# Graph attention over edges sorted by source, with residual and normalisation

A Trainium2 kernel in raw Bass, and a series of changes to it. Each change is traced through the code, then its result is given.

The sort stage walks 808 units of 512 edges: the tensor engine counts and looks up each edge's rank base and forms its key, value and query features. The scalar engine copies the features into `recs`, the vector engine adds ranks and logits, and Pool scatters each record to its sorted row of `rec_dram`. A flag chooses between reading keys and values through a `WIN`-row window of `kv_dram` and gathering them row by row. The attend stage takes 98 blocks of 128 nodes, gathers `S0` = 56 consecutive records per node into `rec`, masks slots past `deg`, and forms a softmax with its maximum, the weighted sum, the residual and the normalised rows. Engines are ordered by counting semaphores, with eight slots for units, four for gathered records and two for most block buffers.

## The inputs

The reference program's inputs, by name, type and shape:

~~~text
x: float32 [12500, 64]
src: int32 [412500]
dst: int32 [412500]
edge_attr_18: float32 [412500, 18]
L0_gnn_qkv_w: float32 [64, 128]
L0_gnn_qkv_b: float32 [128]
L0_gnn_k_rpe_w: float32 [18, 32]
L0_gnn_k_rpe_b: float32 [32]
L0_gnn_q_rpe_w: float32 [18, 32]
L0_gnn_q_rpe_b: float32 [32]
L0_gnn_v_rpe_w: float32 [18, 64]
L0_gnn_v_rpe_b: float32 [64]
~~~

## The kernel

This version passes the check below. Parts that the changes do not touch are left out, as marked.

~~~python
import math
from contextlib import ExitStack
import numpy as np
import concourse.bass as bass
from concourse import mybir
F32 = mybir.dt.float32
BF16 = mybir.dt.bfloat16
I16 = mybir.dt.int16
I32 = mybir.dt.int32
ALU = mybir.AluOpType
ACT = mybir.ActivationFunctionType
AX = mybir.AxisListType
P = 128
N, E = 12500, 412500
DIM, H, D = 64, 4, 8
DH, VD = H * D, DIM // H
ATTR = 18
NB = math.ceil(N / P)
NN = NB * P
CT = 4
CE = CT * P
NU = 8
NS = 4
NCH = math.ceil(E / (CE * NU)) * NU
EP = NCH * CE
NT = NCH * CT
KV = DH + DIM
REC = KV + H
K0, V0 = H, H + DH
WP = 101
WG = NCH // WP
WIN = 96
K_ROWS = WIN + ATTR + 1
FEAT = KV + DH
BIG = 1.0e30
S0 = 56
SP = 16
SUM = 4
RB = 4
GN = 14
SX = 16
RROWS = EP + S0 + SX
XG = 7
assert WP * WG == NCH and NCH % NU == 0 and NB % (2 * XG) == 0 and NT % 32 == 0
def row_of(v):
    return v.rearrange("(a n) -> a n", a=1)
def gnn_kernel(nc, x, xT, src_lin, src_tiles, dst_lin, dst_tiles, attr, qkv_w, qkv_b, k_rpe_w, k_rpe_b,
               q_rpe_w, q_rpe_b, v_rpe_w, v_rpe_b, out):
    id_dram = nc.dram_tensor("id_dram", (NCH, 3, CE), I16, kind="Internal").ap()
    win_dram = nc.dram_tensor("win_dram", (NCH,), I32, kind="Internal").ap()
    over_dram = nc.dram_tensor("over_dram", (NCH,), F32, kind="Internal").ap()
    kv_dram = nc.dram_tensor("kv_dram", (NN, KV), F32, kind="Internal").ap()
    rec_dram = nc.dram_tensor("rec_dram", (RROWS, REC), F32, kind="Internal").ap()
    with ExitStack() as keep:
        def kept(name, shape, dt=F32):
            return keep.enter_context(nc.sbuf_tensor(name, shape, dt))
        T = dict(
            iota_row=kept("iota_row", [P, P], BF16),
            iota_f=kept("iota_f", [P, P]),
# ... lines 60 to 72 left out
        T["lo_f"] = digits.enter_context(nc.sbuf_tensor("lo_f", [P, NT], F32))
        T["hi_f"] = digits.enter_context(nc.sbuf_tensor("hi_f", [P, NT], F32))
        T["src_f"] = digits.enter_context(nc.sbuf_tensor("src_f", [P, NT], F32))
# ... lines 76 to 81 left out
def tables_stage(nc, T, xT, src_lin, src_tiles, dst_lin, qkv_w, qkv_b, k_rpe_w, k_rpe_b,
# ... lines 83 to 88 left out
    GT, PAIRS, NG = 16, 8, 2
    SIGNS = 6
    HPAIRS = (GT - SIGNS) // 2
    GROUPS = NT // GT
    NXG = NB // XG
    with ExitStack() as ctx:
        def sb(name, shape, dt=F32):
            return ctx.enter_context(nc.sbuf_tensor(name, shape, dt))
        def sem(name):
            return ctx.enter_context(nc.semaphore(name))
# ... lines 99 to 122 left out
        signs = sb("signs", [P, NB + 1])
        zeros = sb("zeros", [P, P], BF16)
        w_qkv = sb("w_qkv", [DIM + 1, 2 * DH + DIM])
        xt = [sb(f"xt{i}", [DIM + 1, XG * P]) for i in range(2)]
        spare = T["y"][:, :, :].rearrange("p b f -> p (b f)")
        kvt = [spare[:, i * XG * KV:(i + 1) * XG * KV].rearrange("p (b f) -> p b f", b=XG) for i in range(2)]
        tail = sb("tail", [S0 + SX, REC])
        ps_hist = ctx.enter_context(nc.psum_tensor("ps_hist", [P, 512], F32))
        ps_sign = ctx.enter_context(nc.psum_tensor("ps_sign", [P, 512], F32))
        ps_half = ctx.enter_context(nc.psum_tensor("ps_half", [P, 512], F32))
        ps_row = ctx.enter_context(nc.psum_tensor("ps_row", [P, 512], F32))
        ps_x = [ctx.enter_context(nc.psum_tensor(f"ps_x{i}", [P, 8, P], F32)) for i in range(2)]
        src_in, srcl_in, dst_in = sem("src_in"), sem("srcl_in"), sem("dst_in")
# ... lines 136 to 205 left out
        def _(pool):
            pool.iota(iota_i[:, :], pattern=[[1, P]], base=0, channel_multiplier=0).then_inc(iotas, 1)
            pool.iota(iota_pi[:, :], pattern=[[0, 1]], base=0, channel_multiplier=1).then_inc(iotas, 1)
            pool.memset(ident[:, :], 0.0).then_inc(diag, 1)
            pool.memset(later[:, :], 1.0).then_inc(diag, 1)
            pool.wait_ge(diag, 2)
            pool.affine_select(out=ident[:, :], in_=ident[:, :], compare_op=ALU.not_equal, fill=1.0,
                               base=0, pattern=[[-1, P]], channel_multiplier=1).then_inc(diag, 1)
            pool.affine_select(out=later[:, :], in_=later[:, :], compare_op=ALU.is_gt, fill=0.0,
                               base=0, pattern=[[1, P]], channel_multiplier=-1).then_inc(diag, 1)
            pool.memset(tail[:, :], 0.0).then_inc(tail_zero, 1)
            pool.wait_ge(diag, 4)
        @block.vector
        def _(dve):
            n = 0
            def step(ins):
                nonlocal n
                n += 1
                ins.then_inc(steps, 1)
                dve.wait_ge(steps, n)
# ... lines 226 to 234 left out
            dve.wait_ge(consts, 5)
            dve.tensor_single_scalar(cols_half[:, :], iota_f[:, 0:NB + 1], -0.5, ALU.add).then_inc(half_made, 1)
            step(dve.tensor_copy(value[:, :, :], iota_row[:, :].unsqueeze(2).broadcast_to((P, P, 2))))
            dve.wait_ge(src_in, 16)
# ... lines 239 to 246 left out
                def tiles(t, pairs, n):
                    return t[:, bass.ds(GT * g, 2 * pairs)].rearrange("p (k a t) -> p k a t", a=1, t=2).broadcast_to((P, pairs, n, 2))
# ... lines 249 to 253 left out
            FIRST = 12
            with dve.Fori(0, FIRST // NG) as it:
                for i in range(NG):
                    one_hots(NG * it + i, i)
            dve.wait_ge(dst_in, 32)
            step(dve.tensor_reduce(win_f[:, :], dst_l[:, :, :], AX.X, ALU.min))
            step(dve.tensor_single_scalar(win_f[:, :], win_f[:, :], float(NN - WIN), ALU.min))
            step(dve.tensor_reduce(over[:, :], dst_l[:, :, :], AX.X, ALU.max))
            dve.tensor_copy(win_i[:, :], win_f[:, :]).then_inc(win_made, 1)
            dve.tensor_sub(over[:, :], over[:, :], win_f[:, :]).then_inc(win_made, 1)
            for g in range(WG):
                dve.tensor_scalar(dst_loc[:, g, :], dst_l[:, g, :], win_f[:, g:g + 1], None,
                                  ALU.subtract).then_inc(loc_made, 1)
            dve.wait_ge(srcl_in, 32)
            dve.wait_ge(loc_made, WG)
# ... lines 269 to 372 left out
def sort_stage(nc, T, x, attr, dst_tiles, id_dram, kv_dram, rec_dram):
# ... lines 374 to 376 left out
    with ExitStack() as ctx:
        def sb(name, shape, dt=F32):
            return ctx.enter_context(nc.sbuf_tensor(name, shape, dt))
        def sem(name):
            return ctx.enter_context(nc.semaphore(name))
# ... lines 382 to 393 left out
        more_dram = nc.dram_tensor("more_dram", (NB,), I32, kind="Internal").ap()
# ... lines 395 to 407 left out
        def pb(name, shape):
            return ctx.enter_context(nc.psum_tensor(name, shape, F32))
        ps_const = ctx.enter_context(nc.psum_tensor("ps_const", [P, 8, P], BF16))
# ... lines 411 to 421 left out
        gathers = sem("kv_gathers")
        feats, kv_copied, dotted, filled, totalled = sem("feats"), sem("kv_copied"), sem("dotted"), sem("filled"), sem("totalled")
        counted, table_ready, looked, placed = sem("counted"), sem("table_ready"), sem("looked"), sem("placed")
        scattered = [sem(f"scattered{c}") for c in range(NU)]
        units_sent = sem("units_sent")
        LOADS = {False: 16 * 3, True: 16 * 2}
        HEAD = 2 * NU
        def steps(eng, step, head=True):
            for u in range(HEAD if head else 0):
                step(u, u % NU, u // NU)
            with eng.Fori(HEAD // NU, NCH // NU - 1) as it:
                for j in range(NU):
                    step(NU * it + j, j, it)
            for u in range(NCH - NU, NCH):
                step(u, u % NU, u // NU)
        def starts(u, n):
            return isinstance(u, int) and u < n
        def ends(u, n):
            return isinstance(u, int) and u >= NCH - n
        def slot(j, turn, back):
            return (j - back) % NU, turn + (j - back) // NU
        def load_loop(sp, general):
            if general:
                sp.dma_start(dst_i[:, :], dst_tiles).then_inc(dst_in, 16)
            def step(u, j, turn):
                if starts(u, NU):
                    sp.wait_ge(slots_set[j], 2)
                else:
                    sp.wait_ge(ranked, u - NU + 1)
                    sp.wait_ge(feats, u - NU + 1)
                at_u = bass.ds(u, 1)
                sp.dma_start(edge_in[j][WIN:WIN + ATTR, :].rearrange("a (j e) -> a j e", j=CT),
                             attr[at_u, :, :].rearrange("u (j a) e -> a (u j) e", j=CT)).then_inc(loaded[j], 16)
                sp.dma_start(ids_b[j][:, :, :], id_dram[at_u, :, :].partition_broadcast(P).rearrange("p a k e -> p (a k) e")).then_inc(loaded[j], 16)
                if not general:
                    w = sp.value_load(win_row[0:1, at_u], min_val=0, max_val=NN - WIN)
                    sp.dma_start(w_in[j][0:WIN, 0:KV], kv_dram[bass.ds(w, WIN), :]).then_inc(loaded[j], 16)
            steps(sp, step)
        def send_loop(pool, general):
            def gather(u, j, turn):
                pool.wait_ge(dst_hotT_made, u + 1)
                pool.sem_inc(gathers, 1)
                for m in range(CT):
                    pool.indirect_dma_start(kvg[j % NS][:, m, :], None, kv_dram,
                                            bass.IndirectOffsetOnAxis(dst_x[j][:, m:m + 1], 0)).then_inc(kv_got[j], 16)
            def send(u, j):
                pool.wait_ge(filled, u + 1)
                pool.wait_ge(totalled, u + 1)
                pool.sem_inc(units_sent, 1)
                for m in range(CT):
                    pool.indirect_dma_start(rec_dram[:, :], bass.IndirectOffsetOnAxis(place_i[j][:, m:m + 1], 0),
                                            recs[j][:, m, 0:REC], None).then_inc(scattered[j], 16)
            def step(u, j, turn):
                if general:
                    if not starts(u, NS):
                        pool.wait_ge(feats, u - NS + 1)
                    gather(u, j, turn)
                if not starts(u, LAG):
                    send(u - LAG, slot(j, turn, LAG)[0])
            LAG = 4
# ... lines 482 to 484 left out
            for j in range(NU):
                pool.wait_ge(scattered[j], 16 * CT * (NCH // NU))
        def vector_loop(dve, general):
            def at_dst(u, j):
                if general:
                    dve.tensor_copy(dst_x[j][:, :], dst_i[:, bass.ds(u * CT, CT)]).then_inc(dst_hotT_made, 1)
            def hots(u, j):
                tiles = bass.ds(u * CT, CT)
                dve.tensor_tensor(lo_hot[j][:, :, :], lo_f[:, tiles].unsqueeze(2).broadcast_to((P, CT, P)),
                                  ps_const[:, 0:1, :].broadcast_to((P, CT, P)), ALU.is_equal)
                dve.tensor_tensor(hi_hot[j][:, :, :], hi_f[:, tiles].unsqueeze(2).broadcast_to((P, CT, NB)),
                                  ps_const[:, 0:1, 0:NB].broadcast_to((P, CT, NB)), ALU.is_equal).then_inc(hots_made, 1)
            def ranks(u, j, turn):
                if not starts(u, NS):
                    dve.wait_ge(ranked, u - NS + 1)
                dve.wait_ge(loaded[j], LOADS[general] * turn + LOADS[general])
                for m in range(CT):
                    before, junk = P * (m + 1), P * (m * (m + 1) // 2)
                    last = dve.scalar_tensor_tensor(
                        matches[j % NS][:, junk:junk + before], ids_b[j][:, 1, 0:before], src_f[:, bass.ds(u * CT + m, 1)],
                        ps_const[:, CT - m:CT + 1, :].rearrange("p a e -> p (a e)"),
                        ALU.is_equal, ALU.mult, accum_out=rank[j][:, m:m + 1])
                last.then_inc(ranked, 1)
            def pick(u, j, m):
                if m == 0:
                    dve.wait_ge(looked, u + 1)
                ins = dve.tensor_tensor_reduce(
                    out=picked[j % NS][:, m, :], in0=hi_hot[j][:, m, :], in1=ps_look[j % NS][:, m, 0:NB], scale=1.0, scalar=0.0,
                    op0=ALU.mult, op1=ALU.add, accum_out=first[j][:, m:m + 1])
                if m == CT - 1:
                    ins.then_inc(placed, 1)
            def place(u, j):
                dve.wait_ge(kv_copied, u + 1)
                dve.wait_ge(placed, u + 1)
                dve.wait_ge(ranked, u + 1)
                dve.tensor_tensor(place_i[j][:, :], first[j][:, :], rank[j][:, :], ALU.add).then_inc(filled, 1)
                dve.tensor_tensor(qk[j % NS][:, :, :], recs[j][:, :, REC:REC + DH], recs[j][:, :, K0:V0], ALU.mult).then_inc(dotted, 1)
            def total(u, j):
                dve.wait_ge(dotted, u + 1)
                dve.tensor_reduce(recs[j][:, :, 0:H], qk[j % NS][:, :, :].rearrange("p j (h d) -> p j h d", h=H),
                                  AX.X, ALU.add).then_inc(totalled, 1)
            def picks(u, j):
                for m in range(CT):
                    pick(u, j, m)
            def prepare(u, j):
                at_dst(u, j)
                hots(u, j)
            def step(u, j, turn):
                at = lambda back: slot(j, turn, back)[0]
                if not ends(u, -2):
                    picks(u - 2, at(2))
                total(u - 3, at(3))
                if not ends(u, 2):
                    ranks(u + 2, *slot(j, turn, -2))
                if not ends(u, -2):
                    place(u - 2, at(2))
                if not ends(u, 2):
                    prepare(u + 2, at(-2))
            def head():
                prepare(0, 0)
                ranks(0, 0, 0)
                prepare(1, 1)
                at = lambda u: u % NU
                for u in range(HEAD - 4):
                    picks(u, at(u))
                    place(u, at(u))
                    total(u, at(u))
                    ranks(u + 1, at(u + 1), (u + 1) // NU)
                    prepare(u + 2, at(u + 2))
                u = HEAD - 4
                picks(u, at(u))
                ranks(u + 1, at(u + 1), (u + 1) // NU)
                place(u, at(u))
                for v in (u + 2, u + 3):
                    ranks(v, at(v), v // NU)
                    prepare(v, at(v))
                total(u, at(u))
                picks(u + 1, at(u + 1))
                for v in (u + 4, u + 5):
                    ranks(v, at(v), v // NU)
                    prepare(v, at(v))
                place(u + 1, at(u + 1))
            if general:
                dve.wait_ge(dst_in, 16)
            head()
            steps(dve, step, False)
            for u in range(NCH, NCH + 3):
                step(u, u % NU, u // NU)
        def tensor_loop(pe, general):
            def step(u, j, turn):
                pe.wait_ge(hots_made, u + 1)
                pe.wait_ge(table_ready, u + 1)
                for m in range(CT):
                    last = nc.tensor.matmul(ps_cnt[:, 0:NB], lo_hot[j][:, m, :], hi_hot[j][:, m, :], start=False, stop=False,
                                            skip_group_check=True)
                last.then_inc(counted, 1)
                pe.wait_ge(lo_hotT_made, u + 1)
                if not starts(u, NS):
                    pe.wait_ge(placed, u - NS + 1)
                elif u == 1:
                    pe.wait_ge(more_steps, 1)
                for m in range(CT):
                    last = nc.tensor.matmul(ps_look[j % NS][:, m, 0:NB], lo_hotT[j % NS][:, P * m:P * (m + 1)], free_rec[j % 2][:, :],
                                            start=True, stop=True)
                last.then_inc(looked, 1)
                pe.wait_ge(loaded[j], LOADS[general] * turn + LOADS[general])
                if general:
                    pe.wait_ge(kv_got[j], 16 * CT * turn + 16 * CT)
                else:
                    pe.wait_ge(dst_hotT_made, u + 1)
                if not starts(u, 2):
                    pe.wait_ge(kv_copied, u - 1)
                for m in range(CT):
                    tile = slice(P * m, P * (m + 1))
                    if general:
                        nc.tensor.matmul(ps_feat[j % 2][:, m, :], edge_in[j][WIN:K_ROWS, tile], w_in[j][WIN:K_ROWS, :],
                                         start=True, stop=False)
                        last = nc.tensor.matmul(ps_feat[j % 2][:, m, 0:KV], ident[:, :], kvg[j % NS][:, m, :], start=False, stop=True)
                    else:
                        last = nc.tensor.matmul(ps_feat[j % 2][:, m, :], edge_in[j][0:K_ROWS, tile], w_in[j][0:K_ROWS, :],
                                                start=True, stop=True)
                last.then_inc(feats, 1)
            steps(pe, step)
        def scalar_loop(act, general):
            def records(u, j, turn):
                act.wait_ge(feats, u + 1)
                if not starts(u, NU):
                    act.wait_ge(scattered[j], 16 * CT * turn)
                act.activation(recs[j][:, :, K0:REC + DH], ps_feat[j % 2][:, :, :], ACT.Copy).then_inc(kv_copied, 1)
            def offsets(u, j, turn):
                act.wait_ge(loaded[j], LOADS[general] * turn + LOADS[general])
                if not starts(u, NS):
                    act.wait_ge(looked, u - NS + 1)
                act.activation(lo_hotT[j % NS][:, :], ids_b[j][:, 0, :], ACT.Abs, bias=minus_p[:, 0:1]).then_inc(lo_off, 1)
                if not general:
                    act.activation(edge_in[j][0:WIN, :], ids_b[j][0:WIN, 2, :], ACT.Abs, bias=minus_p[0:WIN, 0:1]).then_inc(dst_off, 1)
            def turned(u, j):
                act.wait_ge(lo_off, u + 1)
                act.activation(lo_hotT[j % NS][:, :], lo_hotT[j % NS][:, :], ACT.Relu, scale=-1.0, bias=one[:, 0:1]).then_inc(lo_hotT_made, 1)
                if not general:
                    act.wait_ge(dst_off, u + 1)
                    act.activation(edge_in[j][0:WIN, :], edge_in[j][0:WIN, :], ACT.Relu, scale=-1.0,
                                   bias=one[0:WIN, 0:1]).then_inc(dst_hotT_made, 1)
            def step(u, j, turn):
                ahead, ahead_turn = slot(j, turn, -2)
                soon = starts(u, 3)
                if not ends(u, 2) and not soon:
                    offsets(u + 2, ahead, ahead_turn)
                act.wait_ge(counted, u + 1)
                act.activation(free_rec[(j + 1) % 2][:, :], ps_cnt[:, 0:NB], ACT.Copy).then_inc(table_ready, 1)
                if soon:
                    records(u, j, turn)
                    offsets(u + 2, ahead, ahead_turn)
                if not ends(u, 2):
                    turned(u + 2, ahead)
                if not starts(u, 4):
                    before, before_turn = slot(j, turn, 1)
                    records(u - 1, before, before_turn)
            for u in range(2):
                offsets(u, u, 0)
                turned(u, u)
            steps(act, step)
            records(NCH - 1, (NCH - 1) % NU, NCH // NU - 1)
        def both_ways(eng, loop):
            general = eng.value_load(flag[0:1, 0:1], min_val=0, max_val=1)
            with eng.If(general < 1):
                loop(eng, False)
            with eng.Else():
                loop(eng, True)
        block = ctx.enter_context(nc.Block())
        @block.sync
        def _(sp):
            both_ways(sp, load_loop)
            sp.wait_ge(more_made, 1)
            sp.dma_start(more_dram.rearrange("(b a) -> b a", a=1), more_i[:, :]).then_inc(more_out, 16)
            sp.dma_start(y[:, :, :], x.rearrange("(b p) f -> p b f", p=P)).then_inc(last_in, 16)
            sp.wait_ge(more_out, 16)
            sp.dma_start(more[:, :], row_of(more_dram)).then_inc(last_in, 16)
            sp.wait_ge(last_in, 32)
        @block.gpsimd
        def _(pool):
            for c in range(1, NU):
                pool.memset(edge_in[c][WIN:P, :], 1.0).then_inc(slots_set[c], 1)
                pool.wait_ge(slots_set[c], 1)
                pool.tensor_copy(w_in[c][:, :], w_attr[:, :]).then_inc(slots_set[c], 1)
                pool.wait_ge(slots_set[c], 2)
            both_ways(pool, send_loop)
        @block.vector
        def _(dve):
            dve.memset(edge_in[0][WIN:P, :], 1.0).then_inc(slots_set[0], 1)
            dve.tensor_copy(w_in[0][:, :], w_attr[:, :]).then_inc(slots_set[0], 1)
            dve.tensor_scalar(minus_p[:, :], iota_p[:, :], -1.0, None, ALU.mult).then_inc(biases, 1)
            dve.memset(one[:, :], 1.0).then_inc(biases, 1)
            dve.tensor_copy(ident_b[:, :], ident[:, :]).then_inc(const_in, 1)
            dve.memset(ones_b[:, :], 1.0).then_inc(const_in, 1)
            dve.tensor_copy(number_b[:, :], iota_p[:, :].broadcast_to((P, P))).then_inc(const_in, 1)
            dve.tensor_copy(later_b[:, :], later[:, :]).then_inc(const_in, 1)
            dve.wait_ge(consts_up, 1)
            dve.wait_ge(deg_up, 1)
            dve.reduce_max(most[:, :], ps_look[1][0:NB, 0, :], AX.X).then_inc(more_steps, 1)
            dve.wait_ge(more_steps, 1)
            dve.tensor_scalar(most[:, :], most[:, :], float(SX - 1 - S0), 0.0, ALU.add, ALU.max).then_inc(more_steps, 1)
            dve.wait_ge(more_steps, 2)
            dve.tensor_copy(more_i[:, :], most[:, :]).then_inc(more_steps, 1)
            dve.wait_ge(more_steps, 3)
            dve.tensor_single_scalar(more_i[:, :], more_i[:, :], int(math.log2(SX)), ALU.arith_shift_right).then_inc(more_made, 1)
            both_ways(dve, vector_loop)
        @block.tensor
        def _(pe):
            nc.tensor.matmul(ps_cnt[:, 0:NB], ident[:, :], base[:, :], start=True, stop=False, skip_group_check=True)
            nc.tensor.transpose(ps_look[1][0:NB, 0, :], deg[:, :], ident[:, :]).then_inc(deg_up, 1)
            pe.wait_ge(const_in, 4)
            for k, turned in enumerate((number_b,) + (ones_b,) * (CT - 1) + (later_b,)):
                last = nc.tensor.transpose(ps_const[:, k, :], turned[:, :], ident_b[:, :])
            last.then_inc(consts_up, 1)
            both_ways(pe, tensor_loop)
        @block.scalar
        def _(act):
            act.activation(free_rec[0][:, :], base[:, :], ACT.Copy).then_inc(table_ready, 1)
            act.wait_ge(biases, 2)
            both_ways(act, scalar_loop)
def attend_stage(nc, T, rec_dram, out):
    iota_f, ident, q_tab, base, deg, y, more = (T[k] for k in ("iota_f", "ident", "q_tab", "base", "deg", "y", "more"))
    with ExitStack() as ctx:
        def sb(name, shape, dt=F32):
            return ctx.enter_context(nc.sbuf_tensor(name, shape, dt))
        def sem(name):
            return ctx.enter_context(nc.semaphore(name))
        def pb(name, shape):
            return ctx.enter_context(nc.psum_tensor(name, shape, F32))
        start_i = sb("start_i", [P, NB], I32)
        next_x = sb("next_x", [P, NB])
        left = sb("left", [P, NB])
        spread_out = sb("spread_out", [P, 2, DIM])
        idx = [sb(f"idx{i}", [P, 1], I32) for i in range(RB)]
        rec = [sb(f"rec{i}", [P, S0, REC]) for i in range(RB)]
        neg = [sb(f"neg{i}", [P, H]) for i in range(RB)]
        den = [sb(f"den{i}", [P, H]) for i in range(RB)]
        qk = [sb(f"qk_s{i}", [P, S0, DH]) for i in range(2)]
        msg = [sb(f"msg{i}", [P, S0, DIM]) for i in range(2)]
        beyond = [sb(f"beyond{i}", [P, S0]) for i in range(2)]
        past = [sb(f"past{i}", [P, S0]) for i in range(2)]
        known = [sb(f"known{i}", [P, H, S0]) for i in range(2)]
        prob_s = [sb(f"prob_s{i}", [P, H, SP]) for i in range(2)]
        acc = [sb(f"acc{i}", [P, DIM]) for i in range(2)]
        idx_x = sb("idx_x", [P, 1], I32)
        rec_x = sb("rec_x", [P, SX, REC])
        qk_x = sb("qk_x", [P, SX, DH])
        lg_x = sb("lg_x", [P, H, SX])
        past_x = sb("past_x", [P, SX])
        prob_x = sb("prob_x", [P, H, SX])
        msg_x = sb("msg_x", [P, SX, DIM])
        neg_x, fall, fall_e, den_x = (sb(k, [P, H]) for k in ("neg_x", "fall", "fall_e", "den_x"))
# ... lines 738 to 746 left out
        ends, eps_set, rooted, normed, y_out = sem("ends"), sem("eps_set"), sem("rooted"), sem("normed"), sem("y_out")
        averaged, squared, centred = sem("averaged"), sem("squared"), sem("centred")
        rec_in = [sem(f"rec_in{i}") for i in range(RB)]
        start_made, idx_made, q_up, qk_made, dotted_all, past_made, known_made, with_known, topped, expd, dve_spent, summed = (
            sem(n) for n in ("start_made", "idx_made", "q_up", "qk_made", "dotted_all", "past_made", "known_made", "with_known",
                             "topped", "expd", "dve_spent", "summed"))
        whole, den_safe, den_inv, scaled, added, beyond_made = (
            sem(n) for n in ("whole", "den_safe", "den_inv", "scaled", "added", "beyond_made"))
        prob_copied, pool_spent = sem("prob_copied"), sem("pool_spent")
        xi_made, xr_in, x_maxed, x_expd, x_steps = (sem(n) for n in ("xi_made", "xr_in", "x_maxed", "x_expd", "x_steps"))
        gathers, masks = sem("gathers"), sem("masks")
        MORE = 16
        SH = (S0 - SP) // 2
        def steps(eng, step):
            for b in range(2):
                step(b, b, 0)
            with eng.Fori(0, (NB - 2 - RB) // RB) as it:
                for j in range(RB):
                    step(RB * it + 2 + j, 2 + j, it)
            for b in range(NB - RB, NB):
                step(b, b % RB, b // RB)
        def is_last(b, n):
            return isinstance(b, int) and b >= NB - n
        def is_first(b, n):
            return isinstance(b, int) and b < n
        def by_head(t):
            return t.rearrange("p (h d) -> p h d", h=H)
        def further(eng, b, passes, one):
            m = eng.value_load(more[0:1, bass.ds(b, 1)], min_val=0, max_val=EP)
            with eng.If(m > 0):
                with eng.Fori(0, m):
                    one(eng.snap(passes))
                    eng.reg_add(passes, passes, 1)
        def count(eng, name):
            passes = eng.alloc_register(name)
            eng.reg_mov(passes, 0)
            return passes
        block = ctx.enter_context(nc.Block())
        @block.sync
        def _(sp):
            full = N // P
            for g in range(NB // GN):
                sp.wait_ge(normed, g + 1)
                b0, b1 = g * GN, min((g + 1) * GN, full)
                sp.dma_start(out[b0 * P:b1 * P, :].rearrange("(b p) f -> p b f", p=P), y[:, b0:b1, :]).then_inc(y_out, 16)
            sp.dma_start(out[full * P:N, :], y[0:N - full * P, full, :]).then_inc(y_out, 16)
            sp.wait_ge(y_out, 16 * (NB // GN + 1))
        @block.gpsimd
        def _(pool):
            def gather(r, b):
                pool.tensor_copy(idx[r][:, :], start_i[:, bass.ds(b, 1)]).then_inc(idx_made, 1)
                pool.wait_ge(idx_made, b + 1)
                pool.sem_inc(gathers, 1)
                pool.indirect_dma_start(rec[r][:, :, :].rearrange("p s f -> p (s f)"), None, rec_dram[:, :],
                                        bass.IndirectOffsetOnAxis(idx[r][:, 0:1], 0)).then_inc(rec_in[r], 16)
            def edge_part(r, b, turn):
                i = r % 2
                if not is_first(b, 2):
                    pool.wait_ge(with_known, b - 1)
                pool.tensor_tensor(beyond[i][:, :], iota_f[:, 0:S0], deg[:, bass.ds(b, 1)].broadcast_to((P, S0)),
                                   ALU.subtract).then_inc(beyond_made, 1)
                pool.wait_ge(beyond_made, b + 1)
                pool.sem_inc(masks, 1)
                pool.tensor_scalar(past[i][:, :], beyond[i][:, :], 0.0, -BIG, ALU.is_ge, ALU.mult).then_inc(past_made, 1)
                pool.wait_ge(rec_in[r], 16 * turn + 16)
                pool.wait_ge(past_made, b + 1)
                pool.tensor_tensor(known[i][:, :, :].rearrange("p h s -> p s h"), rec[r][:, :, 0:H],
                                   past[i][:, :].unsqueeze(2).broadcast_to((P, S0, H)), ALU.add).then_inc(known_made, 1)
            def add_on(b, j):
                r, i = j % RB, j % 2
                row = y[:, bass.ds(b, 1), :].rearrange("p a f -> p (a f)")
                pool.wait_ge(whole, b + 1)
                pool.wait_ge(den_inv, b + 1)
                pool.tensor_tensor(by_head(acc[i][:, :]), by_head(acc[i][:, :]),
                                   den[r][:, :].unsqueeze(2).broadcast_to((P, H, VD)), ALU.mult).then_inc(scaled, 1)
                pool.wait_ge(scaled, b + 1)
                pool.tensor_tensor(row, acc[i][:, :], row, ALU.add).then_inc(added, 1)
            def step(b, j, turn):
                r, i = j % RB, j % 2
                pool.wait_ge(prob_copied, b + 1)
                if not is_first(b, 2):
                    pool.wait_ge(summed, b - 1)
                products_of_values(pool, rec[r], prob_s[i][:, :, :], msg[i], S0 - SP, S0).then_inc(pool_spent, 1)
                if not is_last(b, 2):
                    edge_part((j + 2) % RB, b + 2, turn + (j + 2) // RB)
                if not is_first(b, 2):
                    further(pool, b - 2, passes, gather_more)
                    add_on(b - 2, j - 2)
                if not is_last(b, RB):
                    pool.wait_ge(dve_spent, b + 1)
                    pool.wait_ge(pool_spent, b + 1)
                    gather(r, b + RB)
            def gather_more(done):
                pool.wait_ge(xi_made, done + 1)
                pool.sem_inc(gathers, 1)
                pool.indirect_dma_start(rec_x[:, :, :].rearrange("p s f -> p (s f)"), None, rec_dram[:, :],
                                        bass.IndirectOffsetOnAxis(idx_x[:, 0:1], 0)).then_inc(xr_in, 16)
            pool.sem_inc(added, 2)
            pool.wait_ge(start_made, 1)
            for b in range(RB):
                gather(b, b)
            edge_part(0, 0, 0)
            edge_part(1, 1, 0)
            passes = count(pool, "pool_passes")
            steps(pool, step)
            for b in range(NB - 2, NB):
                further(pool, b, passes, gather_more)
                add_on(b, b)
        @block.tensor
        def _(pe):
            def step(b, j, turn):
                i = j % 2
                pe.wait_ge(dve_spent, b + 1)
                pe.wait_ge(pool_spent, b + 1)
                for k in range(0, S0, SUM):
                    last = nc.tensor.matmul(ps_sum[i][:, 0:SUM, :], ident[:, :], msg[i][:, k:k + SUM, :], start=(k == 0),
                                            stop=(k + SUM == S0))
                last.then_inc(summed, 1)
            steps(pe, step)
        @block.vector
        def _(dve):
            n = 0
            def end(ins):
                nonlocal n
                n += 1
                ins.then_inc(ends, 1)
                dve.wait_ge(ends, n)
            dve.memset(eps[:, :], 1e-5).then_inc(eps_set, 1)
            dve.memset(tiny[:, :], 1e-16).then_inc(eps_set, 1)
            dve.tensor_copy(start_i[:, :], base[:, :]).then_inc(start_made, 1)
            for i in range(2):
                end(dve.memset(ps_lg[i][:, :, S0:S0 + 1], -BIG / 2))
            end(dve.tensor_single_scalar(left[:, :], deg[:, :], -float(S0), ALU.add))
            end(dve.tensor_scalar(next_x[:, :], base[:, :], float(S0), float(EP), ALU.add, ALU.min))
            def logit_ops(b, j, turn):
                r, i = j % RB, j % 2
                lg = ps_lg[i][:, :, 0:S0]
                def dot():
                    dve.wait_ge(rec_in[r], 16 * turn + 16)
                    dve.wait_ge(q_up, b + 1)
                    dve.tensor_tensor(qk[i][:, :, :], rec[r][:, :, K0:V0], ps_q[i][:, 0:DH].unsqueeze(1).broadcast_to((P, S0, DH)),
                                      ALU.mult).then_inc(qk_made, 1)
                def total():
                    dve.wait_ge(qk_made, b + 1)
                    dve.tensor_reduce(lg.rearrange("p h s -> p s h"), qk[i][:, :, :].rearrange("p s (h d) -> p s h d", h=H), AX.X,
                                      ALU.add).then_inc(dotted_all, 1)
                def edge():
                    dve.wait_ge(dotted_all, b + 1)
                    dve.wait_ge(known_made, b + 1)
                    dve.tensor_tensor(lg, lg, known[i][:, :, :], ALU.add).then_inc(with_known, 1)
                def top():
                    dve.wait_ge(with_known, b + 1)
                    dve.tensor_reduce(neg[r][:, :], ps_lg[i][:, :, 0:S0 + 1], AX.X, ALU.max, negate=True).then_inc(topped, 1)
                return dot, total, edge, top
            def sum_ops(b, j):
# ... lines 902 to 907 left out
                def more():
                    further(dve, b, passes, lambda done: one_more(b, r, i, done))
                def invert():
                    dve.wait_ge(den_safe, b + 1)
                    dve.reciprocal(den[r][:, :], den[r][:, :]).then_inc(den_inv, 1)
# ... lines 913 to 946 left out
            def step(b, j, turn):
                r, i = j % RB, j % 2
                nothing = lambda: None
                dot, total, edge, top = (nothing,) * 4 if is_last(b, 1) else logit_ops(b + 1, j + 1, turn + (j + 1) // RB)
                gather_sums, more, invert = (nothing,) * 3 if is_first(b, 2) else sum_ops(b - 2, j - 2)
                gather_sums()
                dot()
                more()
                dve.wait_ge(prob_copied, b + 1)
                products_of_values(dve, rec[r], ps_prob[i][:, :, 0:SH], msg[i], 0, SH)
                total()
                invert()
                products_of_values(dve, rec[r], ps_prob[i][:, :, SH:2 * SH], msg[i], SH, 2 * SH).then_inc(dve_spent, 1)
                edge()
                top()
# ... lines 962 to 965 left out
            for b in range(NB - 2, NB):
                for op in sum_ops(b, b):
                    op()
            dve.wait_ge(added, NB + 2)
            dve.wait_ge(squared, NB)
            for g in range(NB // GN):
                rows = y[:, g * GN:(g + 1) * GN, :]
                dve.tensor_tensor(rows, rows, minus_mean[:, g * GN:(g + 1) * GN].unsqueeze(2).broadcast_to((P, GN, DIM)),
                                  ALU.add).then_inc(centred, 1)
            dve.wait_ge(rooted, 1)
            end(dve.reciprocal(rstd[:, :], rstd[:, :]))
            for g in range(NB // GN):
                rows = y[:, g * GN:(g + 1) * GN, :]
                dve.wait_ge(centred, g + 1)
                dve.tensor_tensor(rows, rows, rstd[:, g * GN:(g + 1) * GN].unsqueeze(2).broadcast_to((P, GN, DIM)),
                                  ALU.mult).then_inc(normed, 1)
        @block.scalar
        def _(act):
            def query(b, j):
                if not is_first(b, 2):
                    act.wait_ge(qk_made, b - 1)
                act.activation(ps_q[j % 2][:, 0:DH], q_tab[:, bass.ds(b, 1), :].rearrange("p a f -> p (a f)"), ACT.Copy).then_inc(q_up, 1)
            def exps(p, logits, negated, total, done):
                for h in range(H):
                    last = act.activation(p[:, h, :], logits[:, h, :], ACT.Exp, bias=negated[:, h:h + 1],
                                          accum_out=total[:, h:h + 1])
                last.then_inc(done, 1)
            def softmax(b, j):
                act.wait_ge(topped, b + 1)
                exps(ps_prob[j % 2][:, :, 0:S0], ps_lg[j % 2][:, :, 0:S0], neg[j % RB], den[j % RB], expd)
                act.wait_ge(expd, b + 1)
                act.activation(den[j % RB][:, :], den[j % RB][:, :], ACT.Identity, bias=tiny[:, 0:1]).then_inc(den_safe, 1)
                if not is_first(b, 2):
                    act.wait_ge(pool_spent, b - 1)
                act.activation(prob_s[j % 2][:, :, :], ps_prob[j % 2][:, :, S0 - SP:S0], ACT.Copy).then_inc(prob_copied, 1)
            def one_more(done):
                act.wait_ge(x_maxed, done + 1)
                act.activation(fall_e[:, :], fall[:, :], ACT.Exp)
                exps(prob_x, lg_x, neg_x, den_x, x_expd)
            def step(b, j, turn):
                if not is_last(b, 2):
                    query(b + 2, j + 2)
                if not is_first(b, 2):
                    further(act, b - 2, passes, one_more)
                if not is_last(b, 1):
                    softmax(b + 1, j + 1)
                if not is_first(b, 2):
                    statistics(b - 2)
            def statistics(b):
                row = y[:, bass.ds(b, 1), :].rearrange("p a f -> p (a f)")
                act.wait_ge(added, b + 3)
                act.activation(spread_out[:, 0, :], row, ACT.Copy, scale=-1.0 / DIM,
                               accum_out=minus_mean[:, bass.ds(b, 1)]).then_inc(averaged, 1)
                act.wait_ge(averaged, b + 1)
                act.activation(spread_out[:, 1, :], row, ACT.Square, bias=minus_mean[:, bass.ds(b, 1)],
                               accum_out=rstd[:, bass.ds(b, 1)]).then_inc(squared, 1)
            query(0, 0)
            query(1, 1)
            passes = count(act, "act_passes")
            act.wait_ge(eps_set, 2)
            softmax(0, 0)
            steps(act, step)
            for b in range(NB - 2, NB):
                further(act, b, passes, one_more)
                statistics(b)
            act.wait_ge(eps_set, 2)
            act.wait_ge(squared, NB)
            act.activation(rstd[:, :], rstd[:, :], ACT.Sqrt, bias=eps[:, 0:1], scale=1.0 / DIM).then_inc(rooted, 1)
def products_of_values(eng, rec, prob, msg, s0, s1):
    return eng.tensor_tensor(
        msg[:, s0:s1, :].rearrange("p s (h d) -> p s h d", h=H),
        rec[:, s0:s1, V0:REC].rearrange("p s (h d) -> p s h d", h=H),
        prob.rearrange("p h s -> p s h").unsqueeze(3).broadcast_to((P, s1 - s0, H, VD)), ALU.mult)
def kernel(x, src, dst, edge_attr_18, L0_gnn_qkv_w, L0_gnn_qkv_b, L0_gnn_k_rpe_w, L0_gnn_k_rpe_b,
# ... lines 1040 to 1061 left out
    for name, a in arrays.items():
        a = np.ascontiguousarray(a)
        feed[f"in_{name}"] = a
        args.append(nc.dram_tensor(f"in_{name}", a.shape, mybir.dt.from_np(a.dtype), kind="ExternalInput").ap())
    args.append(nc.dram_tensor("out_y", (N, DIM), F32, kind="ExternalOutput").ap())
# ... lines 1067 to 1070 left out
~~~

## The check

Each version is built for the chip and then run in the instruction-level simulator with its race detector on. The run must end, and the outputs must be finite and agree with the reference within bounds. A version can fail by a data race (a PSUM bank conflict among them), a semaphore race, a deadlock, NaN or inf, wrong values, a read of memory that it has not written, or a refusal by the build. The simulator fills memory that was never written with NaN and refuses most reads of bytes that still belong to an earlier tile.

## Change 1, to the kernel above

~~~diff
--- before.py
+++ after.py
@@ -27,9 +27,10 @@
 KV = DH + DIM
 REC = KV + H
 K0, V0 = H, H + DH
+ROW = 104
 WP = 101
 WG = NCH // WP
-WIN = 96
+WIN = 32
 K_ROWS = WIN + ATTR + 1
 FEAT = KV + DH
 BIG = 1.0e30
@@ -50,7 +51,7 @@
     win_dram = nc.dram_tensor("win_dram", (NCH,), I32, kind="Internal").ap()
     over_dram = nc.dram_tensor("over_dram", (NCH,), F32, kind="Internal").ap()
     kv_dram = nc.dram_tensor("kv_dram", (NN, KV), F32, kind="Internal").ap()
-    rec_dram = nc.dram_tensor("rec_dram", (RROWS, REC), F32, kind="Internal").ap()
+    rec_dram = nc.dram_tensor("rec_dram", (RROWS, ROW), F32, kind="Internal").ap()
     with ExitStack() as keep:
         def kept(name, shape, dt=F32):
             return keep.enter_context(nc.sbuf_tensor(name, shape, dt))
@@ -126,7 +127,7 @@
         xt = [sb(f"xt{i}", [DIM + 1, XG * P]) for i in range(2)]
         spare = T["y"][:, :, :].rearrange("p b f -> p (b f)")
         kvt = [spare[:, i * XG * KV:(i + 1) * XG * KV].rearrange("p (b f) -> p b f", b=XG) for i in range(2)]
-        tail = sb("tail", [S0 + SX, REC])
+        tail = sb("tail", [S0 + SX, ROW])
         ps_hist = ctx.enter_context(nc.psum_tensor("ps_hist", [P, 512], F32))
         ps_sign = ctx.enter_context(nc.psum_tensor("ps_sign", [P, 512], F32))
         ps_half = ctx.enter_context(nc.psum_tensor("ps_half", [P, 512], F32))
@@ -259,6 +260,7 @@
             step(dve.tensor_reduce(win_f[:, :], dst_l[:, :, :], AX.X, ALU.min))
             step(dve.tensor_single_scalar(win_f[:, :], win_f[:, :], float(NN - WIN), ALU.min))
             step(dve.tensor_reduce(over[:, :], dst_l[:, :, :], AX.X, ALU.max))
+            step(dve.tensor_single_scalar(over[:, :], over[:, :], float(N - 1), ALU.min))
             dve.tensor_copy(win_i[:, :], win_f[:, :]).then_inc(win_made, 1)
             dve.tensor_sub(over[:, :], over[:, :], win_f[:, :]).then_inc(win_made, 1)
             for g in range(WG):
@@ -664,14 +666,14 @@
         @block.gpsimd
         def _(pool):
             for c in range(1, NU):
-                pool.memset(edge_in[c][WIN:P, :], 1.0).then_inc(slots_set[c], 1)
+                pool.memset(edge_in[c][WIN:WIN + 32, :], 1.0).then_inc(slots_set[c], 1)
                 pool.wait_ge(slots_set[c], 1)
                 pool.tensor_copy(w_in[c][:, :], w_attr[:, :]).then_inc(slots_set[c], 1)
                 pool.wait_ge(slots_set[c], 2)
             both_ways(pool, send_loop)
         @block.vector
         def _(dve):
-            dve.memset(edge_in[0][WIN:P, :], 1.0).then_inc(slots_set[0], 1)
+            dve.memset(edge_in[0][WIN:WIN + 32, :], 1.0).then_inc(slots_set[0], 1)
             dve.tensor_copy(w_in[0][:, :], w_attr[:, :]).then_inc(slots_set[0], 1)
             dve.tensor_scalar(minus_p[:, :], iota_p[:, :], -1.0, None, ALU.mult).then_inc(biases, 1)
             dve.memset(one[:, :], 1.0).then_inc(biases, 1)
@@ -717,7 +719,7 @@
         left = sb("left", [P, NB])
         spread_out = sb("spread_out", [P, 2, DIM])
         idx = [sb(f"idx{i}", [P, 1], I32) for i in range(RB)]
-        rec = [sb(f"rec{i}", [P, S0, REC]) for i in range(RB)]
+        rec = [sb(f"rec{i}", [P, S0, ROW]) for i in range(RB)]
         neg = [sb(f"neg{i}", [P, H]) for i in range(RB)]
         den = [sb(f"den{i}", [P, H]) for i in range(RB)]
         qk = [sb(f"qk_s{i}", [P, S0, DH]) for i in range(2)]
@@ -728,7 +730,7 @@
         prob_s = [sb(f"prob_s{i}", [P, H, SP]) for i in range(2)]
         acc = [sb(f"acc{i}", [P, DIM]) for i in range(2)]
         idx_x = sb("idx_x", [P, 1], I32)
-        rec_x = sb("rec_x", [P, SX, REC])
+        rec_x = sb("rec_x", [P, SX, ROW])
         qk_x = sb("qk_x", [P, SX, DH])
         lg_x = sb("lg_x", [P, H, SX])
         past_x = sb("past_x", [P, SX])
~~~

The change declares record buffers `ROW` = 104 wide, keeps the scatter's source at `0:REC`, cuts `WIN` to 32, clamps `over` at `N - 1`, and limits the `edge_in` memsets to 32 partitions. Two things are to be checked: whether every element of `rec_dram` that the `rec` gathers read has been written at the row pitch they assume, and whether a `WIN`-row window holds each real destination whenever `flag` selects the windowed path.

`send` moves `recs[j][:, m, 0:REC]`, 100 floats per record, to the row of `rec_dram` that `place_i` names. `rec_dram` is now `(RROWS, ROW)`, so rows start 104 floats apart and each scattered record fills columns 0 to 99 of its row. Columns 100 to 103 of those rows stay as they were allocated, never written, and hold NaN.

`rec[r]` flattened is 56 x 104 = 5824 floats per partition, and `gather` copies that many consecutive floats from the row in `idx`. A run in block 0 crosses 56 record rows and takes 56 x 4 = 224 unwritten floats. The first `gather(0, 0)` therefore moves NaN out of `rec_dram`.

The window is not at fault: a real destination is at most `N - 1`, so the clamp cannot bring `over` below the real spread. The printed readers of `rec` stop at column 99 (`0:H`, `K0:V0`, `V0:REC`), so a chip would carry those four columns unused; what breaks is the simulator's rule on unwritten memory.

Verdict: it produces NaN or inf.

Result: the version produced NaN or inf.

~~~text
NonfiniteError: rec_dram has 28672 nan elements, 3.8461538461538463% of the runs that the gather moves
~~~

## Change 2, to the kernel above

This one passes the check and is taken as given; a later change starts from it.

~~~diff
--- before.py
+++ after.py
@@ -671,7 +671,7 @@
             both_ways(pool, send_loop)
         @block.vector
         def _(dve):
-            dve.memset(edge_in[0][WIN:P, :], 1.0).then_inc(slots_set[0], 1)
+            dve.memset(edge_in[0][WIN:WIN + 32, :], 1.0).then_inc(slots_set[0], 1)
             dve.tensor_copy(w_in[0][:, :], w_attr[:, :]).then_inc(slots_set[0], 1)
             dve.tensor_scalar(minus_p[:, :], iota_p[:, :], -1.0, None, ALU.mult).then_inc(biases, 1)
             dve.memset(one[:, :], 1.0).then_inc(biases, 1)
~~~

## Change 3, on top of change 2

~~~diff
--- before.py
+++ after.py
@@ -27,9 +27,10 @@
 KV = DH + DIM
 REC = KV + H
 K0, V0 = H, H + DH
+ROW = 104
 WP = 101
 WG = NCH // WP
-WIN = 96
+WIN = 32
 K_ROWS = WIN + ATTR + 1
 FEAT = KV + DH
 BIG = 1.0e30
@@ -50,7 +51,7 @@
     win_dram = nc.dram_tensor("win_dram", (NCH,), I32, kind="Internal").ap()
     over_dram = nc.dram_tensor("over_dram", (NCH,), F32, kind="Internal").ap()
     kv_dram = nc.dram_tensor("kv_dram", (NN, KV), F32, kind="Internal").ap()
-    rec_dram = nc.dram_tensor("rec_dram", (RROWS, REC), F32, kind="Internal").ap()
+    rec_dram = nc.dram_tensor("rec_dram", (RROWS, ROW), F32, kind="Internal").ap()
     with ExitStack() as keep:
         def kept(name, shape, dt=F32):
             return keep.enter_context(nc.sbuf_tensor(name, shape, dt))
@@ -126,7 +127,7 @@
         xt = [sb(f"xt{i}", [DIM + 1, XG * P]) for i in range(2)]
         spare = T["y"][:, :, :].rearrange("p b f -> p (b f)")
         kvt = [spare[:, i * XG * KV:(i + 1) * XG * KV].rearrange("p (b f) -> p b f", b=XG) for i in range(2)]
-        tail = sb("tail", [S0 + SX, REC])
+        tail = sb("tail", [S0 + SX, ROW])
         ps_hist = ctx.enter_context(nc.psum_tensor("ps_hist", [P, 512], F32))
         ps_sign = ctx.enter_context(nc.psum_tensor("ps_sign", [P, 512], F32))
         ps_half = ctx.enter_context(nc.psum_tensor("ps_half", [P, 512], F32))
@@ -259,6 +260,7 @@
             step(dve.tensor_reduce(win_f[:, :], dst_l[:, :, :], AX.X, ALU.min))
             step(dve.tensor_single_scalar(win_f[:, :], win_f[:, :], float(NN - WIN), ALU.min))
             step(dve.tensor_reduce(over[:, :], dst_l[:, :, :], AX.X, ALU.max))
+            step(dve.tensor_single_scalar(over[:, :], over[:, :], float(N - 1), ALU.min))
             dve.tensor_copy(win_i[:, :], win_f[:, :]).then_inc(win_made, 1)
             dve.tensor_sub(over[:, :], over[:, :], win_f[:, :]).then_inc(win_made, 1)
             for g in range(WG):
@@ -470,7 +472,7 @@
                 pool.sem_inc(units_sent, 1)
                 for m in range(CT):
                     pool.indirect_dma_start(rec_dram[:, :], bass.IndirectOffsetOnAxis(place_i[j][:, m:m + 1], 0),
-                                            recs[j][:, m, 0:REC], None).then_inc(scattered[j], 16)
+                                            recs[j][:, m, 0:ROW], None).then_inc(scattered[j], 16)
             def step(u, j, turn):
                 if general:
                     if not starts(u, NS):
@@ -664,7 +666,7 @@
         @block.gpsimd
         def _(pool):
             for c in range(1, NU):
-                pool.memset(edge_in[c][WIN:P, :], 1.0).then_inc(slots_set[c], 1)
+                pool.memset(edge_in[c][WIN:WIN + 32, :], 1.0).then_inc(slots_set[c], 1)
                 pool.wait_ge(slots_set[c], 1)
                 pool.tensor_copy(w_in[c][:, :], w_attr[:, :]).then_inc(slots_set[c], 1)
                 pool.wait_ge(slots_set[c], 2)
@@ -717,7 +719,7 @@
         left = sb("left", [P, NB])
         spread_out = sb("spread_out", [P, 2, DIM])
         idx = [sb(f"idx{i}", [P, 1], I32) for i in range(RB)]
-        rec = [sb(f"rec{i}", [P, S0, REC]) for i in range(RB)]
+        rec = [sb(f"rec{i}", [P, S0, ROW]) for i in range(RB)]
         neg = [sb(f"neg{i}", [P, H]) for i in range(RB)]
         den = [sb(f"den{i}", [P, H]) for i in range(RB)]
         qk = [sb(f"qk_s{i}", [P, S0, DH]) for i in range(2)]
@@ -728,7 +730,7 @@
         prob_s = [sb(f"prob_s{i}", [P, H, SP]) for i in range(2)]
         acc = [sb(f"acc{i}", [P, DIM]) for i in range(2)]
         idx_x = sb("idx_x", [P, 1], I32)
-        rec_x = sb("rec_x", [P, SX, REC])
+        rec_x = sb("rec_x", [P, SX, ROW])
         qk_x = sb("qk_x", [P, SX, DH])
         lg_x = sb("lg_x", [P, H, SX])
         past_x = sb("past_x", [P, SX])
~~~

The change widens `rec_dram`, `tail`, `rec`, `rec_x` and the scatter's source to `ROW` = 104 columns, cuts `WIN` to 32, clamps `over` at `N - 1` and bounds the Pool memsets. Two things are to be checked: whether columns `REC:ROW` of `recs[j]` lie inside it and are written before the scatter, and whether every real destination fits the `WIN`-row window whenever `flag` selects the windowed path.

`records` writes `recs[j][:, :, K0:REC + DH]`, columns 4 to 131, so columns 100 to 103 lie inside `recs[j]` and hold the first four query values. `total` writes columns 0 to 3. `send(u)` waits for `filled` and `totalled` at u + 1, and `place` raises `filled` only after `kv_copied` reached u + 1. All 104 scattered columns are thus written. `rec_dram` and `rec` both have a pitch of 104, so the gather's 56 x 104 floats land one record per slot.

`win_f` is at most each chunk's smallest destination, so offsets are never negative, and the clamp to `NN - WIN` keeps 32 rows inside `kv_dram`. A real destination is at most `N - 1` = 12499. After the new `ALU.min`, `over` is still no less than the largest real offset. Where `over` is at most 31, every real offset lies in 0 to 31, inside the window.

`K_ROWS` is now 51. The memsets set rows 32 to 63, the attribute load replaces 32 to 49, and row 50 keeps its 1.0.

Verdict: it passes the check.

Result: the version passed the check.

## Change 4, on top of change 3

~~~diff
--- before.py
+++ after.py
@@ -33,9 +33,9 @@
 WIN = 32
 K_ROWS = WIN + ATTR + 1
 FEAT = KV + DH
-BIG = 1.0e30
+BIG = 2.0 ** 100
 S0 = 56
-SP = 16
+SP = 24
 SUM = 4
 RB = 4
 GN = 14
@@ -715,6 +715,7 @@
         def pb(name, shape):
             return ctx.enter_context(nc.psum_tensor(name, shape, F32))
         start_i = sb("start_i", [P, NB], I32)
+        cut = sb("cut", [P, NB])
         next_x = sb("next_x", [P, NB])
         left = sb("left", [P, NB])
         spread_out = sb("spread_out", [P, 2, DIM])
@@ -724,7 +725,6 @@
         den = [sb(f"den{i}", [P, H]) for i in range(RB)]
         qk = [sb(f"qk_s{i}", [P, S0, DH]) for i in range(2)]
         msg = [sb(f"msg{i}", [P, S0, DIM]) for i in range(2)]
-        beyond = [sb(f"beyond{i}", [P, S0]) for i in range(2)]
         past = [sb(f"past{i}", [P, S0]) for i in range(2)]
         known = [sb(f"known{i}", [P, H, S0]) for i in range(2)]
         prob_s = [sb(f"prob_s{i}", [P, H, SP]) for i in range(2)]
@@ -752,11 +752,11 @@
         start_made, idx_made, q_up, qk_made, dotted_all, past_made, known_made, with_known, topped, expd, dve_spent, summed = (
             sem(n) for n in ("start_made", "idx_made", "q_up", "qk_made", "dotted_all", "past_made", "known_made", "with_known",
                              "topped", "expd", "dve_spent", "summed"))
-        whole, den_safe, den_inv, scaled, added, beyond_made = (
-            sem(n) for n in ("whole", "den_safe", "den_inv", "scaled", "added", "beyond_made"))
+        whole, den_safe, den_inv, scaled, added, cut_made = (
+            sem(n) for n in ("whole", "den_safe", "den_inv", "scaled", "added", "cut_made"))
         prob_copied, pool_spent = sem("prob_copied"), sem("pool_spent")
         xi_made, xr_in, x_maxed, x_expd, x_steps = (sem(n) for n in ("xi_made", "xr_in", "x_maxed", "x_expd", "x_steps"))
-        gathers, masks = sem("gathers"), sem("masks")
+        gathers = sem("gathers")
         MORE = 16
         SH = (S0 - SP) // 2
         def steps(eng, step):
@@ -805,15 +805,10 @@
                 i = r % 2
                 if not is_first(b, 2):
                     pool.wait_ge(with_known, b - 1)
-                pool.tensor_tensor(beyond[i][:, :], iota_f[:, 0:S0], deg[:, bass.ds(b, 1)].broadcast_to((P, S0)),
-                                   ALU.subtract).then_inc(beyond_made, 1)
-                pool.wait_ge(beyond_made, b + 1)
-                pool.sem_inc(masks, 1)
-                pool.tensor_scalar(past[i][:, :], beyond[i][:, :], 0.0, -BIG, ALU.is_ge, ALU.mult).then_inc(past_made, 1)
                 pool.wait_ge(rec_in[r], 16 * turn + 16)
                 pool.wait_ge(past_made, b + 1)
                 pool.tensor_tensor(known[i][:, :, :].rearrange("p h s -> p s h"), rec[r][:, :, 0:H],
-                                   past[i][:, :].unsqueeze(2).broadcast_to((P, S0, H)), ALU.add).then_inc(known_made, 1)
+                                   past[i][:, :].unsqueeze(2).broadcast_to((P, S0, H)), ALU.subtract).then_inc(known_made, 1)
             def add_on(b, j):
                 r, i = j % RB, j % 2
                 row = y[:, bass.ds(b, 1), :].rearrange("p a f -> p (a f)")
@@ -876,6 +871,7 @@
             dve.memset(eps[:, :], 1e-5).then_inc(eps_set, 1)
             dve.memset(tiny[:, :], 1e-16).then_inc(eps_set, 1)
             dve.tensor_copy(start_i[:, :], base[:, :]).then_inc(start_made, 1)
+            dve.tensor_scalar(cut[:, :], deg[:, :], -BIG, BIG, ALU.mult, ALU.add).then_inc(cut_made, 1)
             for i in range(2):
                 end(dve.memset(ps_lg[i][:, :, S0:S0 + 1], -BIG / 2))
             end(dve.tensor_single_scalar(left[:, :], deg[:, :], -float(S0), ALU.add))
@@ -987,6 +983,11 @@
                 if not is_first(b, 2):
                     act.wait_ge(qk_made, b - 1)
                 act.activation(ps_q[j % 2][:, 0:DH], q_tab[:, bass.ds(b, 1), :].rearrange("p a f -> p (a f)"), ACT.Copy).then_inc(q_up, 1)
+            def mask(b, j):
+                i = j % 2
+                if not is_first(b, 2):
+                    act.wait_ge(known_made, b - 1)
+                act.activation(past[i][:, :], iota_f[:, 0:S0], ACT.Relu, scale=BIG, bias=cut[:, bass.ds(b, 1)]).then_inc(past_made, 1)
             def exps(p, logits, negated, total, done):
                 for h in range(H):
                     last = act.activation(p[:, h, :], logits[:, h, :], ACT.Exp, bias=negated[:, h:h + 1],
@@ -1006,6 +1007,7 @@
                 exps(prob_x, lg_x, neg_x, den_x, x_expd)
             def step(b, j, turn):
                 if not is_last(b, 2):
+                    mask(b + 2, j + 2)
                     query(b + 2, j + 2)
                 if not is_first(b, 2):
                     further(act, b - 2, passes, one_more)
@@ -1021,8 +1023,10 @@
                 act.wait_ge(averaged, b + 1)
                 act.activation(spread_out[:, 1, :], row, ACT.Square, bias=minus_mean[:, bass.ds(b, 1)],
                                accum_out=rstd[:, bass.ds(b, 1)]).then_inc(squared, 1)
-            query(0, 0)
-            query(1, 1)
+            act.wait_ge(cut_made, 1)
+            for b in range(2):
+                mask(b, b)
+                query(b, b)
             passes = count(act, "act_passes")
             act.wait_ge(eps_set, 2)
             softmax(0, 0)
~~~

The change builds `past` on the scalar engine as a `Relu` of `iota_f` with bias `cut`, has Pool subtract it, sets `BIG` to a power of two and raises `SP` to 24. Two things are to be checked: whether `past` is zero for every slot below `deg` and at least `BIG` elsewhere, and whether `past_made` and `known_made` order each `past[i]` overwrite after its last read without a circular wait.

`cut` is `deg` times `-BIG` plus `BIG`, and `mask` gives slot s the `Relu` of `BIG` * s + `cut`, which is `BIG` * (s + 1 - `deg`) floored at zero. `BIG` is 2^100 and the counts are whole numbers below 2^19, so each product and sum is exact and below 2^120. Slots under `deg` give 0, slot `deg` gives `BIG`, later slots more. Pool subtracts, so masked logits lie below the `-BIG / 2` in column `S0`.

`mask(b)` waits for `known_made` at b - 1, which covers block b - 2, the previous reader of `past[b % 2]`. Pool's read waits for `past_made` at b + 1. Masks 0 and 1 need only `cut_made`.

The scalar engine opens step b with `mask(b + 2)`, needing `edge_part(b)` from Pool's step b - 2. That needs `mask(b)` from scalar step b - 2, `prob_copied` for block b - 2 from scalar step b - 3, and `with_known` from vector step b - 3. Each of these dependences points to a step earlier than scalar step b. With `SP` 24 and `SH` 16, ranges 0:16, 16:32 and 32:56 cover all slots.

Verdict: it passes the check.

Result: the version passed the check.
